# A change to a kernel

A Trainium2 kernel in raw Bass. Each change is traced through the code before it is run; then its result is given, and at the end why.

## The inputs

The reference program's inputs, by name, type and shape:

~~~text
x: float32 [16, 256, 512]
ctx_2048: float32 [16, 256, 512]
L0_attn_ln_gamma: float32 [512]
L0_attn_ln_beta: float32 [512]
L0_attn_W_in: float32 [1536, 512]
L0_attn_b_in: float32 [1536]
L0_attn_short_w: float32 [1536, 3]
L0_attn_short_b: float32 [1536]
L0_attn_k: float32 [512, 1024]
L0_attn_conv_bias: float32 [512]
L0_attn_W_out: float32 [512, 512]
L0_attn_b_out: float32 [512]
L0_xattn_ssm_kernel: float32 [32, 512]
L0_xattn_D: float32 [32]
L0_ffn_w1: float32 [2048, 512]
L0_ffn_w2: float32 [512, 2048]
~~~

## The kernel

This version passes the check below. Parts that the changes do not touch are left out, as marked.

~~~python
from contextlib import ExitStack
import concourse.bass as bass
from concourse import mybir
ALU = mybir.AluOpType
ACT = mybir.ActivationFunctionType
AX_X = mybir.AxisListType.X
F32 = mybir.dt.float32
F16 = mybir.dt.float16
BF16 = mybir.dt.bfloat16
U32 = mybir.dt.uint32
P = 128
T, B, D = 16, 256, 512
DC = D // P
E = 3 * D
EC = E // P
F = 2048
FC = F // P
TAPS = 3
WRAP = 2 * T
G8 = P // T
GROUPS = D // G8
HALF = B // P
# ... lines 23 to 28 stand in the diff
QMAX = 127.0
TINY = 1e-30
# ... lines 31 to 37 stand in the diff
    X1, V, X0 = range(3)
    PARTS = 4
    with ExitStack() as ctx:
        def sb(name, shape, dt=F32):
            return ctx.enter_context(nc.sbuf_tensor(name, shape, dt))
        def ps(name, shape, dt=F32):
            return ctx.enter_context(nc.psum_tensor(name, shape, dt))
        def sem(name):
            return ctx.enter_context(nc.semaphore(name))
        x_quad = sb("x_quad", [P, 2, QUAD, D])
# ... lines 48 to 79 left out
        part_raw = [view(x_quad[:, :, :, :], 0, (1, F)), view(x_quad[:, :, :, :], F, (1, F)),
                    *[view(w[name][:, :, :].bitcast(F32), 0, (1, F)) for name in ("w_hi", "w_lo")], view(u[:, :, :], 0, (1, F)),
                    *[view(conv_all[:, :, :, :], n * F, (1, F)) for n in range(3)]]
        part_q = [view(v_ct[:, :, :].bitcast(BF16), n * F, (1, F)) for n in range(2)]
        squares = v_tok[:, :]
        slot_bank = [ps(f"slot_bank{i}", [P, 2, 512]) for i in range(2)]
        turn_bank = [ps(f"turn_bank{i}", [P, 4, P]) for i in range(4)]
# ... lines 87 to 102 left out
        ch_full = sem("ch_full")
# ... lines 104 to 121 left out
        consts_made = sem("consts_made")
# ... lines 123 to 125 left out
        ssm_stored = sem("ssm_stored")
# ... lines 127 to 140 left out
        part_loaded = [sem(f"part_loaded{i}") for i in range(2 * PARTS)]
        squared = sem("squared")
        total_made = sem("total_made")
        summed = sem("summed")
        mean_made = sem("mean_made")
# ... lines 146 to 148 left out
        rounded = sem("rounded")
        ternary = sem("ternary")
        part_turned = sem("part_turned")
# ... lines 152 to 161 stand in the diff
        WOUT_AT = 2
        def raw_w_in(e):
            return view(x_quad[:, :, :, :], e * D, (1, D)) if e < 2 * QUAD else res[:, e - 2 * QUAD, :]
        FIRST_TURNS = KINDS + DC * NQ + DC + KINDS
        def w_bank(e):
            return turn_bank[e % 4 if e < KINDS else (DC * NQ + DC + e) % 4 if e < 2 * KINDS else e % KINDS]
        def x_bank(n):
            return turn_bank[(KINDS + n) % 4 if n < DC * NQ else n % 4]
        def wout_bank(j):
            return turn_bank[(KINDS + DC * NQ + j) % 4]
# ... lines 172 to 179 left out
        def chain_counts(hf, cc, piece):
            return ((hf * DC + cc) * 4 + piece) * 4
        def pieces_after(s):
            return [(cc, piece) for cc in range(DC) for piece in range(4) if 6 * cc + 5 + piece - (cc == DC - 1) == s]
        with nc.Block() as block:
            @block.sync
            def _(sp):
# ... lines 187 to 248 left out
                sp.dma_start(dram["k_scratch"].rearrange("(n p) l -> p n l", p=P), k_circle).then_inc(k_stored, 16)
                sp.wait_ge(ssm_ready, 1)
                sp.dma_start(dram["ssm_scratch"], ssm_pad).then_inc(ssm_stored, 16)
                def fill_blocks(first, count):
                    kd = dram["k_scratch"]
                    for c in range(G8):
                        sp.dma_start(w["block_diag"][c * T:(c + 1) * T, first:first + count, c * T:(c + 1) * T],
                                     bass.AP(kd.tensor, (first * G8 + c) * WRAP, [[1, T], [G8 * WRAP, count], [1, T]])).then_inc(bd_filled, 16)
# ... lines 257 to 267 left out
                for hf in range(HALF):
                    if hf + 1 < HALF:
                        load_quad(NQ + 2)
                        load_quad(NQ + 3)
# ... lines 272 to 277 stand in the diff
                            load_res(R + 2)
# ... lines 279 to 285 stand in the diff
                    hf, q = divmod(Q, NQ)
                    done = hf * DC
# ... lines 288 to 295 left out
                def turn_quad(Q):
                    for dc in range(DC):
# ... lines 298 to 306 left out
                        for t in range(QUAD):
                            last = nc.tensor.transpose(x_bank(n)[:, t, :],
                                                       quad_buf(Q)[:, t, dc * P:(dc + 1) * P], w["ident"][:, :])
                        last.then_inc(x_turned, 1)
# ... lines 311 to 352 left out
                                last = nc.tensor.transpose(out, conv[V][:, T - 1 - j, :], w["ident"][:, :])
                            elif piece == 1:
                                last = nc.tensor.transpose(out, v_tok[:, j * P:(j + 1) * P], w["ident"][:, :])
                            elif piece == 2:
                                last = nc.tensor.matmul(out, v_ct[:, j, :], w["block_diag"][:, T * cc + j, :], start=True, stop=True)
                            else:
                                last = nc.tensor.transpose(out, view(v_tok[:, :], j, (T, P)), w["ident"][:, :])
                        last.then_inc(ch_full, 1)
                def out_step(R):
# ... lines 362 to 370 left out
                    for cc in range(DC):
                        last = nc.tensor.matmul(slot_bank[R // 2 % 2][:, R % 2, :], y[:, cc, t, :], w["wout_t"][:, cc, :],
                                                start=(cc == 0), stop=(cc == DC - 1))
                    last.then_inc(out_full, 1)
                def turn_w_in(cc):
                    for k in range(KINDS):
# ... lines 377 to 382 left out
                        for dc in range(DC):
                            last = nc.tensor.transpose(w_bank(e)[:, dc, :], raw_w_in(e)[:, dc * P:(dc + 1) * P], w["ident"][:, :])
                        last.then_inc(w_turned, 1)
                def turn_w_out():
                    pe.wait_ge(wout_loaded, 16)
                    for j in range(DC):
                        pe.wait_ge(*turn_read(KINDS + DC * NQ + j - 4))
                        for dc in range(DC):
                            last = nc.tensor.transpose(wout_bank(j)[:, dc, :], wout_raw[:, j, dc * P:(dc + 1) * P], w["ident"][:, :])
                        last.then_inc(wout_turned, 1)
                def sum_matrix(m):
                    pe.wait_ge(total_made, m + 1)
# ... lines 395 to 410 stand in the diff
                            last = nc.tensor.transpose(out[:, j * P:(j + 1) * P], src, w["ident16"][:, :])
                        last.then_inc(part_turned, 1)
# ... lines 413 to 416 left out
                for hf in range(HALF):
# ... lines 418 to 437 left out
                    more = hf + 1 < HALF
# ... lines 439 to 442 left out
                    chain_piece(hf, DC - 1, 2, [(x_lo_done, DC * (nxt + 1))] if more else ())
                    if more:
                        turn_quad(nxt + QUAD_AT["C"])
                    chain_piece(hf, DC - 1, 3, [(x_lo_done, DC * (nxt + 2))] if more else ())
                    for t in range(T):
                        out_step(hf * T + t)
                        if not more and t in RMS_AT:
                            sum_matrix(RMS_AT[t])
                        if not more and t in PART_AT:
# ... lines 452 to 457 stand in the diff
                    q = Q % NQ
                    for dc in range(DC):
                        n = DC * Q + dc
                        act.wait_ge(x_turned, n + 1)
                        nc.scalar.copy(x_hi[:, dc, q * 512:(q + 1) * 512], x_bank(n)[:, :, :].rearrange("p t b -> p (t b)")).then_inc(x_hi_done, 1)
                def slot(hf, s):
# ... lines 464 to 467 left out
                    src = slot_bank[n % 2][:, :, :].rearrange("p q n -> p (q n)")
# ... lines 469 to 471 left out
                    if n == 4:
                        act.wait_ge(k_stored, 16)
                        act.wait_ge(ssm_stored, 16)
# ... lines 475 to 477 left out
                    nc.scalar.activation(u[:, TAPS - 1 + t0:TAPS - 1 + t0 + T // 2, :].rearrange("p t b -> p (t b)"), src, ACT.Identity,
                                         scale=w["unscale"][:, e:e + 1], bias=w["bias"][:, e:e + 1]).then_inc(u_done, 1)
# ... lines 480 to 488 left out
                def chain_piece(hf, cc, piece):
# ... lines 490 to 492 left out
                    for k in range(4):
                        n = first + k
                        act.wait_ge(ch_full, n + 1)
                        bank = turn_bank[n % 4]
                        if piece == 0:
                            out = view(v_tok[:, :], 4 * k, (T, P), (1, 4))
                            nc.scalar.copy(out, bank[:, :, :].rearrange("p t c -> p c t")).then_inc(ch_copied, 1)
                        elif piece == 1:
                            nc.scalar.copy(v_ct[:, 4 * k:4 * k + 4, :], bank[:, :, :]).then_inc(ch_copied, 1)
                        else:
                            nc.scalar.copy(v_tok[:, k * 512:(k + 1) * 512], bank[:, :, :].rearrange("p g c -> p (g c)")).then_inc(ch_copied, 1)
# ... lines 504 to 507 left out
                def copy_w_in(i):
                    for e in range(i * KINDS, (i + 1) * KINDS):
                        act.wait_ge(w_turned, e + 1)
                        nc.scalar.copy(w["w_hi"][:, :, e * P:(e + 1) * P], w_bank(e)[:, :, :]).then_inc(w_hi_done, 1)
                def copy_w_out():
                    for j in range(DC):
                        act.wait_ge(wout_turned, j + 1)
                        nc.scalar.copy(w["wout_t"][:, :, j * P:(j + 1) * P], wout_bank(j)[:, :, :]).then_inc(wout_done, 1)
                def square(i):
                    act.wait_ge(part_loaded[i], 16)
                    if i == 0:
                        act.wait_ge(ch_full, 16 * HALF * DC)
# ... lines 520 to 525 stand in the diff
                        bank = turn_bank[2 * (i % 2) + hh][:, :, :].rearrange("p a b -> p (a b)").bitcast(BF16)
                        if i < PARTS:
                            out = view(w["w1_t"], (4 * i + 2 * hh) * P, (P, 2), (F, DC), (1, P))
                        else:
                            out = view(w["w2_t"], hh * (FC // 2) * D + (i - PARTS) * P, (D, FC // 2), (1, P))
                        src = view(bank, 0, (DC * P, 2), (P, DC), (1, P)) if i < PARTS else view(bank, 0, (P, FC // 2), (1, P))
                        nc.scalar.copy(out, src).then_inc(part_done, 1)
# ... lines 533 to 536 left out
                for hf in range(HALF):
                    for s in range(NSLOT):
                        slot(hf, s)
                        if hf == 0:
# ... lines 541 to 547 left out
                            if s in TURN_AT:
                                copy_w_in(TURN_AT[s])
                        for cc, piece in pieces_after(s):
                            chain_piece(hf, cc, piece)
                    if hf + 1 < HALF:
                        split_hi(NQ * (hf + 1) + QUAD_AT["T2"])
                    chain_piece(hf, DC - 1, 2)
                    if hf + 1 < HALF:
                        for q in ("C", 3, 9):
# ... lines 557 to 564 stand in the diff
                    dve.wait_ge(x_loaded[Q], 16)
                    for t in range(QUAD):
                        nc.vector.bn_stats(stats[:, Q, t, :], quad_buf(Q)[:, t, :]).then_inc(x_stats, 1)
                    for t in range(QUAD):
                        dve.wait_ge(x_stats, QUAD * Q + t + 1)
                        nc.vector.bn_aggr(meanvar[:, Q, t, :], stats[:, Q, t, :]).then_inc(x_agg, 1)
                def norm_quad(Q):
                    dve.wait_ge(x_rstd, Q + 1)
                    for t in range(QUAD):
                        x = quad_buf(Q)[:, t, :]
                        last = nc.vector.tensor_scalar(x, x, meanvar[:, Q, t, 0:1], rstd[:, Q, t:t + 1], ALU.subtract, ALU.mult)
                    last.then_inc(x_normed, 1)
                def split_lo(Q):
                    q = Q % NQ
                    for dc in range(DC):
                        n = DC * Q + dc
                        dve.wait_ge(x_hi_done, n + 1)
                        cols = slice(q * 512, (q + 1) * 512)
                        nc.vector.tensor_tensor(x_lo[:, dc, cols], x_bank(n)[:, :, :].rearrange("p t b -> p (t b)"), x_hi[:, dc, cols], ALU.subtract).then_inc(x_lo_done, 1)
# ... lines 584 to 636 left out
                def measure_w_in(i):
                    part = slice(i * KINDS, (i + 1) * KINDS)
                    for e in range(i * KINDS, (i + 1) * KINDS):
                        dve.wait_ge(times_gamma, e + 1)
                        last = nc.vector.tensor_reduce(row_max[:, e:e + 1], raw_w_in(e), AX_X, ALU.max, apply_absolute_value=True)
# ... lines 642 to 649 left out
                    link(nc.vector.tensor_tensor(w["bias"][:, part], w["bias"][:, part], b_in_col[:, part], ALU.add))
                    nc.vector.tensor_tensor(w["tap_scale"][:, part], w["unscale"][:, part], w["taps"][:, part, TAPS - 1], ALU.mult)
                    link(nc.vector.tensor_tensor(w["tap_bias"][:, part], w["bias"][:, part], w["taps"][:, part, TAPS - 1], ALU.mult))
                    nc.vector.tensor_tensor(w["tap_bias"][:, part], w["tap_bias"][:, part], short_b_col[:, part], ALU.add).then_inc(taps_ready, 1)
# ... lines 654 to 658 left out
                def long_kernels():
                    dve.wait_ge(k_loaded, 32)
                    dve.wait_ge(pads_made, 2)
                    nc.vector.tensor_copy(k_circle[:, :, 0:T - 1], k_raw[:, :, T + 1:WRAP])
                    link(nc.vector.tensor_copy(k_circle[:, :, T - 1:WRAP - 1], k_raw[:, :, 0:T]))
# ... lines 664 to 688 stand in the diff
                measure_w_in(0)
                norm_quad(0)
                norm_quad_stats(1)
                split_w_lo(0)
                split_lo(0)
# ... lines 694 to 711 stand in the diff
                            if s in MEASURE_AT:
                                measure_w_in(MEASURE_AT[s])
                            if s in TURN_AT:
                                split_w_lo(TURN_AT[s])
# ... lines 716 to 718 left out
                        if more and s in (12, 18):
                            norm_quad_stats(nxt + s // 6 - 2)
                        elif more and s in (15, 21):
                            norm_quad(nxt + s // 6 - 2)
                    if more:
                        split_lo(nxt)
                        split_lo(nxt + 1)
                    make_y(hf, DC - 1)
                    for t in range(T):
                        R = hf * T + t
                        if more and t + 2 in (3, 9):
                            norm_quad_stats(nxt + QUAD_AT[t + 2])
                        elif more and t + 1 in (3, 9):
                            norm_quad(nxt + QUAD_AT[t + 1])
# ... lines 733 to 742 stand in the diff
            @block.gpsimd
            def _(pool):
                def quad_rstd(Q):
                    pool.wait_ge(x_agg, QUAD * (Q + 1))
                    nc.gpsimd.tensor_scalar(rstd[:, Q, :], meanvar[:, Q, :, 1], EPS, None, ALU.add).then_inc(x_rstd0, 1)
                    pool.wait_ge(x_rstd0, Q + 1)
                    nc.gpsimd.tensor_tensor(rstd[:, Q, :], rstd[:, Q, :], w["neg_half"][:, 0:QUAD], ALU.pow).then_inc(x_rstd, 1)
                def res_rstd_of(R):
# ... lines 751 to 754 left out
                    nc.gpsimd.tensor_scalar(r_rstd[:, i:i + 1], r_meanvar[:, i, 1:2], EPS, None, ALU.add).then_inc(res_rstd0, 1)
# ... lines 756 to 761 left out
                nc.gpsimd.memset(w["ident"][:, :], 0.0).then_inc(ident_made, 1)
# ... lines 763 to 765 left out
                nc.gpsimd.memset(w["neg_half"][:, :], -0.5).then_inc(consts_made, 1)
# ... lines 767 to 781 left out
                for hf in range(HALF):
                    more = hf + 1 < HALF
# ... lines 784 to 787 left out
                    for t in range(T):
# ... lines 789 to 791 left out
                        if not more and t in RMS_AT:
                            m = RMS_AT[t]
                            pool.wait_ge(mean_made, m + 1)
                            nc.gpsimd.tensor_tensor(rms[:, m:m + 1], rms[:, m:m + 1], w["neg_half"][:, 0:1], ALU.pow).then_inc(rms_made, 1)
class Head:
    def __init__(self, c, r=None):
        self.c, self.r = c, r
        self.buf = c % 2
    def back(self, d):
        return Head(self.c - d, self.r)
    def exists(self):
        return self.r is not None or 0 <= self.c < H
    def count(self, per, j):
        v = per * self.c + j
        assert v >= 0
        return v if self.r is None else self.r * (2 * per) + v
    def loads(self):
        v = 16 * (self.c // 2 + 1)
# ... lines 810 to 819 stand in the diff
            return ctx.enter_context(nc.sbuf_tensor(name, shape, dt))
        def ps(name, shape, dt=F32):
# ... lines 822 to 833 stand in the diff
        z_dn = sb("z_dn", [P, 2, T, 4, HD])
        up2 = sb("up2", [P, T, 2 * PLANE])
        up1 = sb("up1", [P, T, PLANE])
        dn2 = sb("dn2", [P, T, 2 * HD])
        dn1 = sb("dn1", [P, T, HD])
        att = sb("att", [P, 2, LB, T * HD])
        x2 = sb("x2", [P, 2, D])
# ... lines 841 to 860 left out
        o = sb("o", [P, 2, D])
# ... lines 862 to 864 left out
        conv_bank = [ps(f"conv_bank{i}", [P, 2, 512]) for i in range(2)]
        back_bank = ps("back_bank", [P, 512])
# ... lines 867 to 881 stand in the diff
        z_zeroed = sem("z_zeroed")
        eps_made = sem("eps_made")
# ... lines 884 to 912 left out
        def steps(engine, body):
# ... lines 914 to 916 left out
            if LOOP:
                with engine.Fori(0, PAIRED) as r:
                    body(Head(FIRST, r))
                    body(Head(FIRST + 1, r))
            else:
                for n in range(FIRST, FIRST + 2 * PAIRED):
                    body(Head(n))
            for n in range(FIRST + 2 * PAIRED, H + 2):
                body(Head(n))
        with nc.Block() as block:
            @block.sync
            def _(sp):
# ... lines 929 to 947 stand in the diff
                        sp.wait_ge(a_steps, head.back(2).count(3, 1))
                    start()
                def store(head):
# ... lines 951 to 965 stand in the diff
                steps(sp, body)
                store(Head(H - 1))
                for i in range(2):
# ... lines 969 to 983 stand in the diff
                    for lb in range(LB):
                        last = nc.tensor.transpose(back_bank[:, lb * P:(lb + 1) * P], x1_tok[:, head.buf, lb * P:(lb + 1) * P], w["ident"][:, :])
                    last.then_inc(x1_turned, 1)
                def convolve(head, tb, blocks):
                    if blocks[0] == 0:
                        if tb == 0:
                            pe.wait_ge(toep_loaded[head.buf], head.loads())
                            pe.wait_ge(kv_done, head.count(1, 1))
# ... lines 992 to 995 left out
                    for sb_ in blocks:
                        for hh in range(2):
                            last = nc.tensor.matmul(view(conv_bank[tb % 2][:, hh, :], 0, (ROW64, T // 2), (1, PAIRS)),
# ... lines 999 to 1001 left out
                    if blocks[-1] == tb:
                        last.then_inc(conv_full, 1)
                def turn_back(head):
# ... lines 1005 to 1009 left out
                    for lb in range(LB):
                        last = nc.tensor.transpose(back_bank[:, lb * P:(lb + 1) * P], att[:, head.buf, lb, :], w["ident"][:, :])
                    last.then_inc(att_back, 1)
                def turn_hq(head):
                    pe.wait_ge(hq_rounded, head.count(1, 1))
                    for k, bank in enumerate((hq_bank, ff_bank)):
# ... lines 1016 to 1018 left out
                        for i in range(FC // 2):
                            fc = k * FC // 2 + i
                            last = nc.tensor.transpose(out[:, i * P:(i + 1) * P], hq[:, fc * P:(fc + 1) * P], w["ident16"][:, :])
                        last.then_inc(hq_turned, 1)
                def ffn2(head):
                    for fc in range(FC):
                        if fc % (FC // 2) == 0:
                            pe.wait_ge(hq_t_done, head.count(2, 1 + 2 * fc // FC))
                        last = nc.tensor.matmul(hq_bank[:, :], hq_t[:, fc, :], w["w2_t"][:, fc, :], start=(fc == 0), stop=(fc == FC - 1))
                    last.then_inc(ff2_full, 1)
                def turn_xq(head):
                    pe.wait_ge(xq_steps, head.count(7, 7))
                    if head.back(-2).exists():
                        pe.wait_ge(kx_done, head.back(-2).count(1, 1))
                    out = ctx_bank[:, :].bitcast(BF16)
                    for dc in range(DC):
                        last = nc.tensor.transpose(out[:, dc * P:(dc + 1) * P], xq[:, head.buf, dc * P:(dc + 1) * P], w["ident16"][:, :])
                    last.then_inc(xq_turned, 1)
                def ffn1(head):
                    pe.wait_ge(xq_t_done, head.count(1, 1))
                    for k in range(4):
                        bank = (ff_bank, back_bank)[k % 2]
                        if k >= 2:
                            pe.wait_ge(g_done, head.count(4, k - 1))
                        elif k == 1 and head.back(-2).exists():
                            pe.wait_ge(qx_done, head.back(-2).count(1, 1))
# ... lines 1045 to 1047 left out
                            pe.wait_ge(hq_t_done, head.back(1).count(2, 2))
                        for dc in range(DC):
# ... lines 1050 to 1056 stand in the diff
                        convolve(n, 1, [0, 1])
                    if n.back(1).exists():
                        turn_back(n.back(1))
                    if n.exists():
                        convolve(n, 2, [0, 1, 2])
# ... lines 1062 to 1068 stand in the diff
                        convolve(n, 3, [0, 1])
                    if n.back(1).exists():
                        turn_xq(n.back(1))
                    if n.exists():
                        convolve(n, 3, [2, 3])
                    if n.back(1).exists():
# ... lines 1075 to 1077 left out
            def _(act):
                def reverse_ctx(head):
# ... lines 1080 to 1097 stand in the diff
                        act.wait_ge(hq_turned, head.back(1).count(2, 2))
                    nc.scalar.activation(hq[:, :], hq_f[:, :], ACT.Identity, bias=w["minus_round"][:, 0:1]).then_inc(hq_rounded, 1)
                def copy_hq(head):
                    if head.c >= 1:
                        act.wait_ge(ff2_full, head.back(1).count(1, 1))
                    for k, bank in enumerate((hq_bank, ff_bank)):
                        act.wait_ge(hq_turned, head.count(2, k + 1))
                        nc.scalar.copy(hq_t[:, k * FC // 2:(k + 1) * FC // 2, :].rearrange("p f n -> p (f n)"), bank[:, :].bitcast(BF16)).then_inc(hq_t_done, 1)
                def copy_xq(head):
# ... lines 1107 to 1109 left out
                    nc.scalar.copy(xq_t[:, :, :].rearrange("p c n -> p (c n)"), ctx_bank[:, :].bitcast(BF16)[:, 0:D]).then_inc(xq_t_done, 1)
                def gelu(head):
                    if head.c >= 1:
                        act.wait_ge(hq_steps, head.back(1).count(5, 4))
                    for k in range(4):
# ... lines 1115 to 1129 stand in the diff
                        copy_xq(n.back(1))
                        gelu(n.back(1))
                steps(act, body)
            @block.vector
            def _(dve):
                def products(head):
                    dve.wait_ge(kx_done, head.count(1, 1))
                    if head.c >= 2:
                        dve.wait_ge(conv_full, head.back(2).count(4, 4))
# ... lines 1139 to 1142 left out
                    nc.vector.tensor_tensor(view(kv[:, head.buf, :, :], 4 * HD, (PAIRS, LB * T), (1, 4)),
                                            view(kx[:, :, :], 0, (W2, LB * T), (1, 4)),
                                            view(kx[:, :, :], 4, (W2, LB * T), (1, 4)), ALU.mult).then_inc(kv_done, 1)
                def times_q(head, tb):
                    b = tb % 2
                    dve.wait_ge(conv_full, head.count(4, tb + 1))
                    if tb == 0:
                        dve.wait_ge(qx_done, head.count(1, 1))
# ... lines 1151 to 1257 left out
            def _(pool):
# ... lines 1259 to 1277 left out
                def rstd(head, steps_, mv, out, half, done, used, per, j):
# ... lines 1279 to 1281 left out
                    nc.gpsimd.tensor_tensor(out[:, :], mv[:, 1:2], eps_col[:, :], ALU.add).then_inc(half, 1)
# ... lines 1283 to 1288 left out
                def body(n):
# ... lines 1290 to 1296 left out
                    if n.back(2).exists():
                        rstd(n.back(2), o_steps, o_mv, o_rstd, o_rstd0, o_rstd1, o_done, 1, 1)
                    if n.exists():
                        add_up(n, 3)
                steps(pool, body)
def build(nc, dram):
    with ExitStack() as ctx:
        def sb(name, shape, dt=F32):
            return ctx.enter_context(nc.sbuf_tensor(name, shape, dt))
# ... lines 1306 to 1326 stand in the diff
    "L0_attn_conv_bias": "conv_bias", "L0_attn_W_out": "W_out", "L0_xattn_ssm_kernel": "ssm_kernel",
    "L0_xattn_D": "ssm_D", "L0_ffn_w1": "w1", "L0_ffn_w2": "w2",
}
def kernel(**inputs):
# ... lines 1331 to 1335 left out
    arrays, dram = {}, {}
    for name, short in _INPUTS.items():
        a = _np.ascontiguousarray(inputs[name])
        arrays[f"in_{short}"] = a
        dram[short] = nc.dram_tensor(f"in_{short}", a.shape, _mybir.dt.from_np(a.dtype), kind="ExternalInput").ap()
    dram["out"] = nc.dram_tensor("out_0", (T, B, D), F32, kind="ExternalOutput").ap()
    dram["k_scratch"] = nc.dram_tensor("k_scratch", (D, WRAP), F32).ap()
    dram["ssm_scratch"] = nc.dram_tensor("ssm_scratch", (H, TOEP), F32).ap()
    dram["x1_scratch"] = nc.dram_tensor("x1_scratch", (T, B, D), F32).ap()
# ... lines 1345 to 1347 left out
~~~

## The check

Each version is built for the chip and then run in the instruction-level simulator with its race detector on. The run must end, and the outputs must be finite and agree with the reference within bounds. A version can fail by a data race, a semaphore race, a deadlock, NaN or inf, wrong values, a read of memory that it has not written, or a refusal by the build. The simulator fills memory that was never written with NaN and refuses most reads of bytes that still belong to an earlier tile.

## Change 1, to the kernel above

~~~diff
--- before.py
+++ after.py
@@ -23,6 +23,7 @@
 QUAD = 4
 NQ = T // QUAD
 H, HD, L = 32, 8, 512
+LB = L // P
 TOEP = P + L
 EPS = 1e-5
 ROUND = 12582912.0
@@ -31,7 +32,7 @@
 def view(ap, offset, *dims):
     return bass.AP(ap.tensor, ap.offset + offset, [ap.ap[0], *[list(d) for d in dims]])
 LOOP = False
-def hyena_block(nc, w, dram):
+def hyena_block(nc, w, early, dram):
     NSLOT = 2 * 3 * DC
     KINDS = EC // DC
     KIND_AT = (1, 2, 0)
@@ -152,10 +153,11 @@
         part_done = sem("part_done")
         def quad_buf(Q):
             return y[:, Q, :, :].rearrange("p t b -> p (t b)").rearrange("p (t d) -> p t d", d=D) if Q < NQ else x_quad[:, Q % 2, :, :]
-        RMS_AT = {3: 0, 8: 1}
-        ROUND_AT = {4: 0, 5: 1, 6: 2, 7: 3, 9: 4, 10: 5, 11: 6, 12: 7}
-        PART_AT = {6: 0, 7: 1, 8: 2, 9: 3, 11: 4, 12: 5, 13: 6, 14: 7}
-        TURN_AT = {3: 1, 9: 2, 15: 3}
+        TOTAL_AT = {2: 0, 5: 1}
+        RMS_AT = {3: 0, 6: 1}
+        ROUND_AT = {4 + i: i for i in range(2 * PARTS)}
+        PART_AT = {6 + i: i for i in range(2 * PARTS)}
+        TURN_AT = {3: 1, 10: 2, 16: 3}
         SUM_AT = {0: 1, 5: 2, 11: 3}
         MEASURE_AT = {1: 1, 6: 2, 12: 3}
         SCALE_AT = {2: 1, 7: 2, 13: 3}
@@ -272,6 +274,11 @@
                     else:
                         for i in range(2 * PARTS):
                             load_part(i)
+                        sp.wait_ge(ch_full, chain_counts(HALF - 1, DC - 1, 3))
+                        sp.wait_ge(ssm_stored, 16)
+                        for h in range(2):
+                            sp.dma_start(early["ctx_tok"][:, h, :], dram["ctx"][:, h * HD:(h + 1) * HD, :]).then_inc(early["ctx_loaded"][h], 16)
+                            sp.dma_start(early["toep"][:, h, :], toeplitz(dram, h)).then_inc(early["toep_loaded"][h], 16)
                     for t in range(T):
                         R = hf * T + t
                         if R + 2 < HALF * T:
@@ -279,7 +286,6 @@
                         store_res(R)
                 for i in range(4):
                     sp.wait_ge(res_stored[i], 16 * (HALF * T // 4))
-                sp.wait_ge(ssm_stored, 16)
             @block.tensor
             def _(pe):
                 def free_banks(Q):
@@ -395,16 +401,14 @@
                     if m == 0:
                         pe.wait_ge(consts_made, 2)
                         pe.wait_ge(y_done, 4 * HALF * DC)
-                    else:
-                        pe.wait_ge(part_done, 1)
                     nc.tensor.matmul(turn_bank[0][:, 0, m:m + 1], ones[:, :], total[:, m:m + 1], start=True, stop=True).then_inc(summed, 1)
                 def turn_part(i):
                     pe.wait_ge(ternary, i + 1)
                     for hh in range(2):
                         if i >= 2:
                             pe.wait_ge(part_done, 2 * (i - 2) + hh + 1)
-                        if i in (0, 2) and hh == 0:
-                            pe.wait_ge(mean_made, i // 2 + 1)
+                        if i == 0 and hh == 0:
+                            pe.wait_ge(mean_made, 2)
                         out = turn_bank[2 * (i % 2) + hh][:, :, :].rearrange("p a b -> p (a b)").bitcast(BF16)
                         for j in range(FC // 2):
                             src = part_q[i % 2][:, (hh * FC // 2 + j) * P:(hh * FC // 2 + j + 1) * P]
@@ -452,6 +456,11 @@
                             turn_part(PART_AT[t])
                         if hf + 1 < HALF and t in (3, 9):
                             turn_quad(NQ * (hf + 1) + QUAD_AT[t])
+                pe.wait_ge(early["ctx_reversed"], 1)
+                pe.wait_ge(part_done, 2 * (2 * PARTS - 2) + 1)
+                for lb in range(L // P):
+                    last = nc.tensor.transpose(turn_bank[0][:, lb, :], early["ctx_rev"][:, 0, lb * P:(lb + 1) * P], w["ident"][:, :])
+                last.then_inc(early["ctx_turned"], 1)
             @block.scalar
             def _(act):
                 def split_hi(Q):
@@ -520,6 +529,11 @@
                     else:
                         act.wait_ge(squared, i)
                     nc.scalar.activation(squares, part_raw[i], ACT.Square, accum_out=sums[:, i // PARTS, i % PARTS:i % PARTS + 1]).then_inc(squared, 1)
+                def make_ternary(i):
+                    act.wait_ge(rounded, i + 1)
+                    if i >= 2:
+                        act.wait_ge(part_turned, 2 * (i - 1))
+                    nc.scalar.activation(part_q[i % 2], part_raw[i], ACT.Identity, bias=w["minus_round"][:, 0:1]).then_inc(ternary, 1)
                 def copy_part(i):
                     for hh in range(2):
                         act.wait_ge(part_turned, 2 * i + hh + 1)
@@ -557,8 +571,18 @@
                             split_hi(NQ * (hf + 1) + QUAD_AT[q])
                 for i in range(2 * PARTS):
                     square(i)
+                act.wait_ge(consts_made, 3)
+                make_ternary(0)
                 for i in range(2 * PARTS):
+                    if i + 1 < 2 * PARTS:
+                        make_ternary(i + 1)
                     copy_part(i)
+                    if i == PARTS - 1:
+                        for h in range(2):
+                            act.wait_ge(early["ctx_loaded"][h], 16)
+                            reverse_blocks(nc, early, h).then_inc(early["ctx_reversed"], 1)
+                act.wait_ge(early["ctx_turned"], 1)
+                copy_twice(nc, early["kx"], turn_bank[0][:, :, :].rearrange("p a b -> p (a b)")).then_inc(early["kx_done"], 1)
             @block.vector
             def _(dve):
                 def norm_quad_stats(Q):
@@ -664,25 +688,23 @@
                     nc.vector.tensor_tensor(k_circle[:, :, T - 1], k_circle[:, :, T - 1], conv_bias_col[:, :], ALU.add).then_inc(k_ready, 1)
                     dve.wait_ge(ssm_loaded, 32)
                     nc.vector.tensor_tensor(ssm_pad[:, P:P + 1], ssm_pad[:, P:P + 1], ssm_d_col[:, :], ALU.add).then_inc(ssm_ready, 1)
-                def mean_of(m):
+                def total_of(m):
                     dve.wait_ge(squared, PARTS * (m + 1))
                     nc.vector.tensor_reduce(total[:, m:m + 1], sums[:, m, :], AX_X, ALU.add).then_inc(total_made, 1)
+                def mean_of(m):
                     dve.wait_ge(summed, m + 1)
                     nc.vector.tensor_scalar(rms[:, m:m + 1], turn_bank[0][:, 0, m:m + 1], 1.0 / (F * D), EPS, ALU.mult, ALU.max).then_inc(mean_made, 1)
                     dve.wait_ge(rms_made, m + 1)
                     nc.vector.reciprocal(w["inv_rms"][:, m:m + 1], rms[:, m:m + 1]).then_inc(inv_made, 1)
-                def make_ternary(i):
+                def round_part(i):
                     m = i // PARTS
                     if i % PARTS == 0:
                         dve.wait_ge(rms_made, m + 1)
                     dve.wait_ge(part_loaded[i], 16)
+                    dve.wait_ge(squared, i + 1)
                     nc.vector.tensor_scalar(part_raw[i], part_raw[i], rms[:, m:m + 1], 1.0, ALU.mult, ALU.min).then_inc(clipped, 1)
                     dve.wait_ge(clipped, i + 1)
                     nc.vector.tensor_scalar(part_raw[i], part_raw[i], -1.0, ROUND, ALU.max, ALU.add).then_inc(rounded, 1)
-                    dve.wait_ge(rounded, i + 1)
-                    if i >= 2:
-                        dve.wait_ge(part_turned, 2 * (i - 1))
-                    nc.vector.tensor_scalar(part_q[i % 2], part_raw[i], -ROUND, None, ALU.add).then_inc(ternary, 1)
                 nc.vector.memset(u[:, 0:TAPS - 1, :], 0.0).then_inc(u_zeroed, 1)
                 sum_beta(0)
                 norm_quad_stats(0)
@@ -694,18 +716,19 @@
                 norm_quad(1)
                 norm_quad_stats(2)
                 split_lo(1)
+                norm_quad_stats(3)
                 norm_quad(2)
-                norm_quad_stats(3)
                 norm_quad(3)
                 for hf in range(HALF):
                     more = hf + 1 < HALF
                     nxt = NQ * (hf + 1)
                     for s in range(NSLOT):
+                        if hf == 0 and s == 0:
+                            split_lo(2)
+                            split_lo(3)
                         slot(hf, s)
                         if hf == 0:
                             if s == 0:
-                                split_lo(2)
-                                split_lo(3)
                                 long_kernels()
                             if s in SUM_AT:
                                 sum_beta(SUM_AT[s])
@@ -733,10 +756,12 @@
                         res_stat(R)
                         if t >= 1:
                             res_norm(R - 1)
+                        if not more and t in TOTAL_AT:
+                            total_of(TOTAL_AT[t])
                         if not more and t in RMS_AT:
                             mean_of(RMS_AT[t])
                         if not more and t in ROUND_AT:
-                            make_ternary(ROUND_AT[t])
+                            round_part(ROUND_AT[t])
                         if more and t in (3, 9):
                             split_lo(nxt + QUAD_AT[t])
                     res_norm(hf * T + T - 1)
@@ -810,10 +835,17 @@
         return v if self.r is None else self.r * 16 + v
     def index(self, engine):
         return self.c if self.r is None else engine.snap(self.r * 2 + self.c)
-def heads_block(nc, w, dram):
+def toeplitz(dram, h):
+    src = dram["ssm_scratch"]
+    return bass.AP(src.tensor, h * TOEP + 1, [[1, P], [1, L]])
+def reverse_blocks(nc, early, buf):
+    ctx, rev = (early[name][:, buf, :].rearrange("p (n l) -> p n l", l=P) for name in ("ctx_tok", "ctx_rev"))
+    return nc.scalar.copy(rev, ctx[:, :, ::-1])
+def copy_twice(nc, out, bank):
+    return nc.scalar.copy(out.rearrange("p n (r i) -> p n r i", r=2), view(bank, 0, (HD, LB * T), (0, 2), (1, HD)))
+def heads_block(nc, w, early, dram):
     PAIRS = 36
     ROW64 = 64
-    LB = L // P
     PLANE = 12
     with ExitStack() as ctx:
         def sb(name, shape, dt=F32):
@@ -822,12 +854,10 @@
             return ctx.enter_context(nc.psum_tensor(name, shape, dt))
         def sem(name):
             return ctx.enter_context(nc.semaphore(name))
-        ctx_tok = sb("ctx_tok", [P, 2, L])
-        ctx_rev = sb("ctx_rev", [P, 2, L])
+        ctx_tok, toep, kx = early["ctx_tok"], early["toep"], early["kx"]
+        ctx_rev = early["ctx_rev"]
         x1_tok = sb("x1_tok", [P, 2, L])
         x1_res = sb("x1_res", [P, 2, L])
-        toep = sb("toep", [P, 2, L])
-        kx = sb("kx", [P, LB * T, 2 * HD])
         qx = sb("qx", [P, 2, LB * T, 2 * HD])
         kv = sb("kv", [P, 2, LB * T, PAIRS])
         z_up = sb("z_up", [P, 2, T, 4 * PLANE])
@@ -867,15 +897,12 @@
         ctx_bank = ps("ctx_bank", [P, 512])
         hq_bank = ps("hq_bank", [P, 512])
         ff_bank = ps("ff_bank", [P, 512])
-        ctx_loaded = [sem(f"ctx_loaded{i}") for i in range(2)]
+        ctx_loaded, toep_loaded = early["ctx_loaded"], early["toep_loaded"]
         x1_loaded = [sem(f"x1_loaded{i}") for i in range(2)]
         x1r_loaded = [sem(f"x1r_loaded{i}") for i in range(2)]
-        toep_loaded = [sem(f"toep_loaded{i}") for i in range(2)]
         stored = [sem(f"stored{i}") for i in range(2)]
-        ctx_reversed = sem("ctx_reversed")
-        ctx_turned = sem("ctx_turned")
+        ctx_reversed, ctx_turned, kx_done = (early[name] for name in ("ctx_reversed", "ctx_turned", "kx_done"))
         x1_turned = sem("x1_turned")
-        kx_done = sem("kx_done")
         qx_done = sem("qx_done")
         kv_done = sem("kv_done")
         conv_full = sem("conv_full")
@@ -929,19 +956,19 @@
                 def load(name, tile, head, loaded):
                     src = rows(name, head, sp)
                     return lambda: sp.dma_start(tile[:, head.buf, :], src).then_inc(loaded[head.buf], 16)
-                def load_tokens(head):
-                    for name, tile, loaded, turned in (("ctx", ctx_tok, ctx_loaded, ctx_reversed), ("x1_scratch", x1_tok, x1_loaded, x1_turned)):
-                        start = load(name, tile, head, loaded)
-                        if head.c >= 2:
-                            sp.wait_ge(turned, head.back(2).count(1, 1))
-                        start()
+                def load_ctx(head):
+                    start = load("ctx", ctx_tok, head, ctx_loaded)
+                    sp.wait_ge(ctx_reversed, head.back(2).count(1, 1))
+                    start()
+                def load_x1(head):
+                    start = load("x1_scratch", x1_tok, head, x1_loaded)
+                    if head.c >= 2:
+                        sp.wait_ge(x1_turned, head.back(2).count(1, 1))
+                    start()
                 def load_toep(head):
-                    src = dram["ssm_scratch"]
-                    offset = head.index(sp) * TOEP + 1
-                    ap = bass.AP(src.tensor, offset, [[1, P], [1, L]])
-                    if head.c >= 2:
-                        sp.wait_ge(conv_full, head.back(2).count(4, 4))
-                    sp.dma_start(toep[:, head.buf, :], ap).then_inc(toep_loaded[head.buf], 16)
+                    src = toeplitz(dram, head.index(sp))
+                    sp.wait_ge(conv_full, head.back(2).count(4, 4))
+                    sp.dma_start(toep[:, head.buf, :], src).then_inc(toep_loaded[head.buf], 16)
                 def load_residual(head):
                     start = load("x1_scratch", x1_res, head, x1r_loaded)
                     if head.c >= 2:
@@ -951,15 +978,15 @@
                     dst = rows("out", head, sp)
                     sp.wait_ge(o_done, head.count(1, 1))
                     sp.dma_start(dst, o[:, head.buf, :]).then_inc(stored[head.buf], 16)
-                load_tokens(Head(0))
-                load_toep(Head(0))
-                load_tokens(Head(1))
+                load_x1(Head(0))
+                load_x1(Head(1))
                 def body(n):
                     if n.back(-2).exists():
-                        load_tokens(n.back(-2))
+                        load_ctx(n.back(-2))
+                        load_x1(n.back(-2))
                     if n.exists():
                         load_residual(n)
-                    if n.back(-1).exists():
+                    if n.c >= 1 and n.back(-1).exists():
                         load_toep(n.back(-1))
                     if n.back(3).exists():
                         store(n.back(3))
@@ -969,15 +996,15 @@
                     sp.wait_ge(stored[i], 16 * (H // 2))
             @block.tensor
             def _(pe):
-                def turn_tokens(head):
+                def turn_ctx(head):
                     pe.wait_ge(ctx_reversed, head.count(1, 1))
-                    if head.c >= 1:
-                        pe.wait_ge(kx_done, head.back(1).count(1, 1))
+                    pe.wait_ge(kx_done, head.back(1).count(1, 1))
                     if head.c >= 3:
                         pe.wait_ge(xq_t_done, head.back(3).count(1, 1))
                     for lb in range(LB):
                         last = nc.tensor.transpose(ctx_bank[:, lb * P:(lb + 1) * P], ctx_rev[:, head.buf, lb * P:(lb + 1) * P], w["ident"][:, :])
                     last.then_inc(ctx_turned, 1)
+                def turn_x1(head):
                     pe.wait_ge(x1_loaded[head.buf], head.loads())
                     if head.c >= 2:
                         pe.wait_ge(a_steps, head.back(2).count(3, 1))
@@ -1050,7 +1077,7 @@
                             last = nc.tensor.matmul(bank[:, :], xq_t[:, dc, :], w["w1_t"][:, dc, k * 512:(k + 1) * 512],
                                                     start=(dc == 0), stop=(dc == DC - 1))
                         last.then_inc(ff1_full, 1)
-                turn_tokens(Head(0))
+                turn_x1(Head(0))
                 def body(n):
                     if n.exists():
                         convolve(n, 0, [0])
@@ -1062,7 +1089,8 @@
                     if n.back(2).exists():
                         turn_hq(n.back(2))
                     if n.back(-1).exists():
-                        turn_tokens(n.back(-1))
+                        turn_ctx(n.back(-1))
+                        turn_x1(n.back(-1))
                     if n.back(2).exists():
                         ffn2(n.back(2))
                     if n.exists():
@@ -1080,18 +1108,16 @@
                     act.wait_ge(ctx_loaded[head.buf], head.loads())
                     if head.c >= 2:
                         act.wait_ge(ctx_turned, head.back(2).count(1, 1))
-                    nc.scalar.copy(ctx_rev[:, head.buf, :].rearrange("p (b l) -> p b l", b=LB),
-                                   view(ctx_tok[:, head.buf, :], P - 1, (P, LB), (-1, P))).then_inc(ctx_reversed, 1)
-                def copy_tokens(head):
+                    reverse_blocks(nc, early, head.buf).then_inc(ctx_reversed, 1)
+                def copy_ctx(head):
                     act.wait_ge(ctx_turned, head.count(1, 1))
-                    if head.c >= 1:
-                        act.wait_ge(kv_done, head.back(1).count(1, 1))
-                    twice = ((HD, LB * T), (0, 2), (1, HD))
-                    nc.scalar.copy(kx[:, :, :].rearrange("p n (r i) -> p n r i", r=2), view(ctx_bank[:, :], 0, *twice)).then_inc(kx_done, 1)
+                    act.wait_ge(kv_done, head.back(1).count(1, 1))
+                    copy_twice(nc, kx, ctx_bank[:, :]).then_inc(kx_done, 1)
+                def copy_x1(head):
                     act.wait_ge(x1_turned, head.count(1, 1))
                     if head.c >= 2:
                         act.wait_ge(z_done, head.back(2).count(4, 4))
-                    nc.scalar.copy(qx[:, head.buf, :, :].rearrange("p n (r i) -> p n r i", r=2), view(back_bank[:, :], 0, *twice)).then_inc(qx_done, 1)
+                    copy_twice(nc, qx[:, head.buf, :, :], back_bank[:, :]).then_inc(qx_done, 1)
                 def round_hq(head):
                     act.wait_ge(hq_steps, head.count(5, 4))
                     if head.c >= 1:
@@ -1115,15 +1141,14 @@
                         act.wait_ge(ff1_full, head.count(4, k + 1))
                         nc.scalar.activation(g[:, k * 512:(k + 1) * 512], (ff_bank, back_bank)[k % 2][:, :], ACT.Gelu,
                                              scale=x_unscale[:, head.buf:head.buf + 1]).then_inc(g_done, 1)
-                reverse_ctx(Head(0))
-                copy_tokens(Head(0))
-                reverse_ctx(Head(1))
+                copy_x1(Head(0))
                 def body(n):
                     if n.back(2).exists():
                         round_hq(n.back(2))
                         copy_hq(n.back(2))
                     if n.back(-1).exists():
-                        copy_tokens(n.back(-1))
+                        copy_ctx(n.back(-1))
+                        copy_x1(n.back(-1))
                     if n.back(-2).exists():
                         reverse_ctx(n.back(-2))
                     if n.back(1).exists():
@@ -1306,21 +1331,32 @@
         w = {
             "ident": sb("ident", [P, P]), "ident16": sb("ident16", [P, P], BF16), "neg_half": sb("neg_half", [P, QUAD]),
             "inv_rms": sb("inv_rms", [P, 2]), "minus_round": sb("minus_round", [P, 1]),
+            "block_diag": sb("block_diag", [P, GROUPS, P]),
             "x_hi": sb("x_hi", [P, DC, T * P], F16), "x_lo": sb("x_lo", [P, DC, T * P], F16),
         }
         w["w1_t"] = w["x_hi"][:, :, :].bitcast(BF16)
         w["w2_t"] = w["x_lo"][:, :, :].bitcast(BF16).rearrange("p c (k e) -> p (c k) e", e=D)
+        early = {name: view(w["block_diag"][:, :, :], n * 2 * L, *dims) for n, (name, dims) in enumerate((
+            ("ctx_tok", ((L, 2), (1, L))),
+            ("ctx_rev", ((L, 2), (1, L))),
+            ("toep", ((L, 2), (1, L))),
+            ("kx", ((2 * HD, LB * T), (1, 2 * HD))),
+        ))}
+        for name in ("ctx_reversed", "ctx_turned", "kx_done"):
+            early[name] = ctx.enter_context(nc.semaphore(name))
+        for name in ("ctx_loaded", "toep_loaded"):
+            early[name] = [ctx.enter_context(nc.semaphore(f"{name}{i}")) for i in range(2)]
         with ExitStack() as first:
             def sb_first(name, shape, dt=F32):
                 return first.enter_context(nc.sbuf_tensor(name, shape, dt))
             w.update({
                 "w_hi": sb_first("w_hi", [P, DC, E], F16), "w_lo": sb_first("w_lo", [P, DC, E], F16),
-                "wout_t": sb_first("wout_t", [P, DC, D]), "block_diag": sb_first("block_diag", [P, GROUPS, P]),
+                "wout_t": sb_first("wout_t", [P, DC, D]),
                 "taps": sb_first("taps", [P, EC, TAPS]), "bias": sb_first("bias", [P, EC]), "unscale": sb_first("unscale", [P, EC]),
                 "tap_scale": sb_first("tap_scale", [P, EC]), "tap_bias": sb_first("tap_bias", [P, EC]),
             })
-            hyena_block(nc, w, dram)
-        heads_block(nc, w, dram)
+            hyena_block(nc, w, early, dram)
+        heads_block(nc, w, early, dram)
 _INPUTS = {
     "x": "x", "ctx_2048": "ctx", "L0_attn_ln_gamma": "ln_gamma", "L0_attn_ln_beta": "ln_beta", "L0_attn_W_in": "W_in",
     "L0_attn_b_in": "b_in", "L0_attn_short_w": "short_w", "L0_attn_short_b": "short_b", "L0_attn_k": "k",
~~~

### Trace

1. Hunks in order.
- `LB` becomes global and `hyena_block` takes `early`.
- Tables: `TOTAL_AT`, `RMS_AT`, `ROUND_AT`, `PART_AT` and `TURN_AT` change.
- SP: early DMAs fill `early["ctx_tok"]` and `early["toep"]`; the tail wait on `ssm_stored` goes.
- PE: `sum_matrix` loses its `part_done` wait, `turn_part(0)` waits `mean_made` 2, and an early ctx transpose goes to `turn_bank[0]`.
- ACT: `make_ternary`, two `reverse_blocks` and one `copy_twice` arrive.
- DVE: `mean_of` is split, `round_part` is added, stats(3) precedes norm(2), and `split_lo(2)` and `split_lo(3)` precede slot 0.
- Heads: the token load, turn and copy are split, with head 0's ctx part (and the first two toep and ctx loads) removed.
- `build`: `block_diag` moves to the outer stack, and `early` is four views of it plus seven semaphores.

2. View sizes. `GROUPS` = 512/8 = 64, so `block_diag` holds 8192 floats per partition. The views start at 0, 1024, 2048 and 3072. `kx` needs 2*8*4*16 = 1024 floats, so they end at 4096 without overlap. The heads phase gains 32 KiB and drops ctx_tok, ctx_rev, toep and kx at 4 KiB each, a net of 16 KiB. Full totals are hidden in both phases; the printed heads tiles are modest.

3. Can the early DMA hit `block_diag` while PE still reads it? Its only printed reader is piece 2. `chain_counts(1, 3, 3)` = ((4+3)*4+3)*4 = 124. Piece 2 of the last chunk makes `ch_full` 121 to 124, so the SP wait covers all of its matmuls. ACT writes `ctx_rev` and `kx` only after `square(0)` waited `ch_full` 128. Closed.

4. Is `ssm_scratch` written before the toep loads? SP waits `ssm_stored` 16, the full completion count the Trainium skill (DMA: Bandwidth & Descriptors) requires for a DMA that reads another's output. The highest element for row h is h*640+1+127+511 = h*640+639, inside the row. The removed tail wait is covered by this one.

5. Sum matrices and bank 0. PE t=3 does m=0 after `y_done` 32. DVE reads column 0 in `mean_of(0)`, then waits `rms_made` 1, which Pool gives only after `mean_made` 1. `total_of(1)` at t=5 follows that on DVE, and PE's m=1 at t=6 waits `total_made` 2. Could PE write the bank while DVE reads it? No: the read has completed by then. `turn_part(0)`, also at t=6, waits `mean_made` 2. The dropped `part_done` wait guarded a part turned before m=1; now no part is turned that early.

6. In-place rounding. `square(i)` reads `part_raw[i]`; `round_part(i)` now waits `squared` i+1, so the overwrite follows. Its two DVE steps are joined by `clipped`. Parts 0 to 3 use rms column 0 from t=4; parts 4 to 7 start at t=8, after `mean_of(1)` at t=6.

7. Ternary on ACT. `part_q` aliases `v_ct`. Its printed reader is PE piece 2, behind `ch_full` 128. `make_ternary(2)` waits `part_turned` 2 (part 0 turned); `make_ternary(7)` waits 12 (parts 0 to 5). PE then waits `ternary` i+1. `ACT.Identity` with the `minus_round` bias gives -1, 0 or 1 exactly in bf16. `consts_made` 3 needs a third increment, on unprinted Pool lines; neg_half, ones and minus_round are three plausible constants, but this remains unseen.

8. Deadlock among ACT, PE and DVE? ACT at i issues ternary i+1, needing part i-1 turned and `rounded` i+2. PE turns part i-1 with `ternary` i and part i-3 copied, both already done. DVE rounds part i+1 at t=5+i, needing PE's `out_step` there, which follows `turn_part(i-2)`. At i=6, DVE t=11 needs PE past part 4; ACT has issued ternaries through 6 and copied part 5. No cycle. `total_of(1)` at t=5 needs `squared` 8, hence all part loads, which SP issues before its new waits and before t=0 stores. `ctx_loaded` depends on no late ACT work.

9. Early transpose. The last users of `turn_bank[0]` are i=6, hh=0, whose copy brings `part_done` to 13, and the wait is 2*6+1 = 13. `ctx_reversed` 1 covers buffer 0. ACT copies to `kx` after `ctx_turned` 1. Bank 0 has no concurrent access.

10. Start order on DVE. Stats(3) needs only `x_loaded[3]`, and quads stay in order for Pool's `quad_rstd`. Does `split_lo(2)` before slot 0 hang? It waits `x_hi_done` from ACT; even if ACT takes its own slot 0 first, that one copies `slot_bank` to `u` using products of quads 0 and 1, with no need of DVE's slot 0. PE and ACT lines around it are hidden; nothing printed closes a loop.

11. `TURN_AT` 9 to 10 and 15 to 16. Chain pieces fall at 5-8, 11-14, 17-20, 22-25, so turns keep the same place between chains on all three engines. Weights for chunks 2 and 3 are first needed at 12 and 18. Measure at 6 and 12 and scale at 7 and 13 still come before the turns. Quad 5's reload of x_quad needs turns through e=7, done at s=10 without DVE s=12.

12. Heads counts. At entry `ctx_reversed` = 2, `ctx_turned` = 1, `kx_done` = 1, `ctx_loaded` = `toep_loaded` = 16 each. `turn_ctx(1)` waits 2 and 1; `copy_ctx(1)` waits `kv_done` 1. `load_ctx(2)` waits `ctx_reversed` 1; `reverse_ctx(2)` waits `ctx_loaded[0]` 32 and `ctx_turned` 1. `load_toep` is skipped at n=0 and at n=1 loads head 2 after `conv_full` 4. Head 31 is loaded at n=30, after head 29's `conv_full` 120. All match the removed first calls.

13. Legality. The source slice `[:, h*HD:(h+1)*HD, :]` is 16x8x512 into 128x512; `rows` is hidden and probably has the same form. `ctx[:, :, ::-1]` describes the old start at P-1 and step -1, if the slicing accepts it. `copy_twice` has the old three dimensions, and PSUM is legal for ACT to read.

14. Weighing. No printed line gives a fault. The riskiest new access is the early write into `block_diag`, closed by `ch_full` 124. What remains is unseen: the third constant increment, the reversed slice and the heads space. The forecast is a pass.

Verdict before the run: it passes the check (chance of passing: 79 in 100).

### Result

The version passed the check.

## Why change 1 passed

A near version deadlocked:

~~~text
DeadlockException: Deadlock detected!
simulate(): machine quiescent with 14 timeline(s) still parked — deadlock:
  Core 0: PE waits for ACT, ACT waits for PE.
  Core 0: PE is stuck at I-2511 (Matmult, kernel.py:406): part_done (Sem195) is 0 and must be >= 1. ACT I-3243 (TensorCopy, kernel.py:548) would add 1, but ACT is stuck at it; 15 more instructions would add to it.
  Core 0: ACT is stuck at I-3243 (TensorCopy, kernel.py:548): part_turned (Sem194) is 0 and must be >= 1. PE I-2521 (Matmult, kernel.py:417) would add 1, but comes 9 instructions after I-2511, where PE is stuck; 15 more instructions would add to it.
[cut]
~~~

From that version to this one:

~~~diff
--- before.py
+++ after.py
@@ -402,6 +402,4 @@
                         pe.wait_ge(consts_made, 2)
                         pe.wait_ge(y_done, 4 * HALF * DC)
-                    else:
-                        pe.wait_ge(part_done, 1)
                     nc.tensor.matmul(turn_bank[0][:, 0, m:m + 1], ones[:, :], total[:, m:m + 1], start=True, stop=True).then_inc(summed, 1)
                 def turn_part(i):
@@ -410,6 +408,6 @@
                         if i >= 2:
                             pe.wait_ge(part_done, 2 * (i - 2) + hh + 1)
-                        if i in (0, 2) and hh == 0:
-                            pe.wait_ge(mean_made, i // 2 + 1)
+                        if i == 0 and hh == 0:
+                            pe.wait_ge(mean_made, 2)
                         out = turn_bank[2 * (i % 2) + hh][:, :, :].rearrange("p a b -> p (a b)").bitcast(BF16)
                         for j in range(FC // 2):
~~~

In this version `RMS_AT` and `PART_AT` both hold t=6, and PE calls `sum_matrix(1)` before `turn_part(0)`. The near version still had `pe.wait_ge(part_done, 1)` in `sum_matrix`. `part_done` comes from `copy_part(0)`, which waits for `part_turned`, and PE raises that only in `turn_part(0)`, after the wait. The message shows this ring: PE is stuck with `part_done` 0, ACT with `part_turned` 0, and the PE instruction that would add to it comes after I-2511.

The wait fitted the old tables, where parts 0 and 1 were turned at t=6 and 7 and m=1 ran at t=8: bank 0 then held a turned part that ACT had to copy first. Now no part is turned before m=1, so the wait protects nothing.

Dropping it is safe only with the other edit. `turn_part(0)` writes `turn_bank[0]`, where DVE reads both sums. `pe.wait_ge(mean_made, 2)` holds PE until the second read has completed. With the old value 1 at part 0, nothing printed would hold the transposes behind the read of column 1 (not run). The m=1 matmul itself follows the read of column 0, because `total_made` 2 comes after `mean_of(0)` on DVE, which waited for `rms_made` 1. The rule comes from the code and the message.

On a chip. No chip run of this version is shown, and a pass in the simulator leaves that open.

The trace in hindsight. The forecast was right. Step 5 decided it: no part is turned before m=1, and `mean_made` 2 guards bank 0 at part 0. Step 8 then rightly found no ring among ACT, PE and DVE.

Step 11 is false in "Chain pieces fall at 5-8, 11-14, 17-20, 22-25". `NSLOT` is 2*3*4 = 24, so the last slot is 23. Only pieces 0 and 1 of the last chunk fall in slots, at 22 and 23; pieces 2 and 3 run after the loop. The turns at 10 and 16 stay clear either way.

Steps 2, 7, 10 and 13 rested partly on left-out lines or a guess. The pass settles the space, the third `consts_made` increment, the early `split_lo` and the reversed slice for this build and simulator.

To carry over. When a schedule table moves a step ahead of the one whose completion it used to await, run each wait inside it in the engine's new order. If the wait goes, check that the later writer of the same PSUM bank now waits for the last read.
